# A change to a kernel

A Trainium2 kernel in Tile for eight cores. Each change is traced through the code before it is run; then its result is given, and at the end why.

## The inputs

From the reference program:

~~~python
kernel_name = 'mk_seq_preln_d1_jaxref_r8_412ad1'
_drawn_inputs = setup_float32
def setup_float32(seed: int=0):
    np.random.seed(seed)
    _w = jnp.asarray
    def _L0_attn_setup():
        import jax, jax.numpy as jnp
        import numpy as np
        HIDDEN = 256
        N_HEADS = 16
        HEAD_DIM = HIDDEN // N_HEADS
        def rotate_half(x):
            x1, x2 = jnp.split(x, 2, axis=-1)
            return jnp.concatenate([-x2, x1], axis=-1)
        key = jax.random.key(0)
        k0, k1, k2, k3, k4 = jax.random.split(key, 5)
        B, S = (1, 256)
        scale = 1.0 / np.sqrt(HIDDEN)
        return {'hidden_states': jax.random.normal(k0, (B, S, HIDDEN), dtype=jnp.float32), 'Wq': jax.random.normal(k1, (HIDDEN, HIDDEN), dtype=jnp.float32) * scale, 'Wk': jax.random.normal(k2, (HIDDEN, HIDDEN), dtype=jnp.float32) * scale, 'Wv': jax.random.normal(k3, (HIDDEN, HIDDEN), dtype=jnp.float32) * scale, 'Wo': jax.random.normal(k4, (HIDDEN, HIDDEN), dtype=jnp.float32) * scale, 'gate': jnp.zeros((1, N_HEADS, 1, 1), dtype=jnp.float32)}
    _L0_attn_in = _L0_attn_setup()
    def _L0_ffn_setup():
        import jax, jax.numpy as jnp
        import numpy as np
        B, S, H, F, E, K = (2, 128, 256, 688, 8, 2)
        key = jax.random.key(0)
        k0, k1, k2, k3, k4 = jax.random.split(key, 5)
        x = jax.random.normal(k0, (B, S, H), dtype=jnp.float32)
        router_w = jax.random.normal(k1, (E, H), dtype=jnp.float32) * 0.02
        gate_w = jax.random.normal(k2, (E, F, H), dtype=jnp.float32) * 0.02
        up_w = jax.random.normal(k3, (E, F, H), dtype=jnp.float32) * 0.02
        down_w = jax.random.normal(k4, (E, H, F), dtype=jnp.float32) * 0.02
        return {'x': x, 'router_w': router_w, 'gate_w': gate_w, 'up_w': up_w, 'down_w': down_w}
    _L0_ffn_in = _L0_ffn_setup()
    _d = {'L0_attn_hidden_states': _L0_attn_in['hidden_states'], 'L0_attn_Wq': _L0_attn_in['Wq'], 'L0_attn_Wk': _L0_attn_in['Wk'], 'L0_attn_Wv': _L0_attn_in['Wv'], 'L0_attn_Wo': _L0_attn_in['Wo'], 'L0_attn_gate': _L0_attn_in['gate'], 'L0_ffn_router_w': _L0_ffn_in['router_w'], 'L0_ffn_gate_w': _L0_ffn_in['gate_w'], 'L0_ffn_up_w': _L0_ffn_in['up_w'], 'L0_ffn_down_w': _L0_ffn_in['down_w']}
    _x0 = _d['L0_attn_hidden_states']
    _d['L0_attn_hidden_states'] = jax.random.normal(jax.random.fold_in(jax.random.key(0), 1), (1, 1024, 256), dtype=_x0.dtype)
    del _x0
    return _d
def setup_float32(seed=0):
    import zlib
    import numpy as np
    out = dict(_drawn_inputs(seed))
    spreads = {'L0_attn_gate': (0.0, 0.8)}
    factors = {'L0_ffn_router_w': 3.276,
     'L0_ffn_gate_w': 2.879,
     'L0_ffn_up_w': 2.855,
     'L0_ffn_down_w': 2.86}
    for name, (base, spread) in spreads.items():
        noise = np.random.default_rng([zlib.crc32(name.encode()), seed]).standard_normal(out[name].shape)
        drawn = base * np.exp(spread * noise) if base else spread * noise
        out[name] = jnp.asarray(drawn.astype(out[name].dtype))
    for name, factor in factors.items():
        out[name] = (out[name] * factor).astype(out[name].dtype)
    return out
def setup_inputs():
    return {k: jnp.asarray(v).astype(jnp.bfloat16) for k, v in setup_float32(0).items()}
~~~

## The kernel

This version passes the check below.

~~~python
import ml_dtypes
import numpy as np
import concourse.bass as bass
import concourse.tile as tile
from concourse import mybir
F32 = mybir.dt.float32
BF = mybir.dt.bfloat16
ALU = mybir.AluOpType
AF = mybir.ActivationFunctionType
CORES = ("core_a", "core_b", "hbm")
GROUPS = [list(range(8))]
S, H, NH, HD, E, FF = 1024, 256, 16, 16, 8, 688
T = 128
NCH = 6
CH = [128] * 5 + [48]
CAP = 64
def input_shard_spec():
    return {
        "L0_attn_hidden_states": (None, CORES, None),
        "L0_ffn_gate_w": (CORES, None, None),
        "L0_ffn_up_w": (CORES, None, None),
        "L0_ffn_down_w": (CORES, None, None),
    }
def _rope_table():
    inv = (1.0 / np.float32(10000.0) ** (np.arange(0, H, 2, dtype=np.float32) / np.float32(H))).astype(np.float32)
    t = np.arange(S, dtype=np.float32)
    fr = (t[:, None] * inv[None, :]).astype(np.float32).astype(np.float64)
    c, s = np.cos(fr).T, np.sin(fr).T
    tab = np.stack([c, -s, s], axis=1)
    tab = tab.reshape(128, 3, 8, T).transpose(2, 0, 1, 3)
    return np.ascontiguousarray(tab).astype(ml_dtypes.bfloat16)
def _const_table():
    p = np.arange(128)
    ident = np.eye(128)
    mask8 = (p[:, None] // HD == np.arange(8)[None, :]).astype(np.float64)
    mask4 = ((p[:, None] // HD) % 4 == np.arange(4)[None, :]).astype(np.float64)
    z = np.zeros((128, 4))
    return np.concatenate([ident, mask8, mask4, z], axis=1).astype(ml_dtypes.bfloat16)
def _slot_table():
    p = np.arange(128)
    tri = (p[:, None] < p[None, :]).astype(np.float64) - 256.0 * np.eye(128)
    iota = np.broadcast_to(np.arange(CAP) - 256.0, (128, CAP))
    return np.concatenate([tri, iota], axis=1).astype(ml_dtypes.bfloat16)
def kernel(tc: tile.TileContext, ins: dict, outs: list) -> None:
    nc = tc.nc
    x_d = ins["L0_attn_hidden_states"]
    out_d = outs[0]
    rope_d = nc.inline_tensor(_rope_table(), name="rope_tab")
    slot_d = nc.inline_tensor(_slot_table(), name="slot_tab")
    cst_d = nc.inline_tensor(_const_table(), name="cst_tab")
    with tc.sbuf_pool(name="sb", bufs=1) as sp, tc.sbuf_pool(name="wk", bufs=2) as wk, tc.psum_pool(name="ps", bufs=1) as pp:
        def mtile(name, shape=(128, 512), dt=F32):
            return pp.tile(list(shape), dt, tag="m", bufs=4, name=name)
        gw, uw, dw = ins["L0_ffn_gate_w"], ins["L0_ffn_up_w"], ins["L0_ffn_down_w"]
        wn = {n: sp.tile([128, 2, H], BF, name=f"wn_{n}") for n in "qkvo"}
        xt = sp.tile([128, H], BF, name="xt")
        cst = sp.tile([128, 144], BF, name="cst")
        rope = sp.tile([128, 3, T], BF, name="rope")
        gate = sp.tile([128, NH], BF, name="gate")
        gn = sp.tile([128, NCH, H], BF, name="gn")
        un = sp.tile([128, NCH, H], BF, name="un")
        dn = sp.tile([128, 2, FF], BF, name="dn")
        rw_n = sp.tile([8, H], BF, name="rw_n")
        slot = sp.tile([128, 128 + CAP], BF, name="slot")
        def wload(eng, n):
            eng.dma_start(out=wn[n][:], in_=ins[f"L0_attn_W{n}"].rearrange("(a p) h -> p a h", p=128))
        nc.scalar.dma_start(out=cst[:], in_=cst_d[:])
        nc.sync.dma_start(out=xt[:], in_=x_d[0])
        wload(nc.sync, "k")
        wload(nc.scalar, "q")
        wload(nc.scalar, "v")
        nc.scalar.dma_start(out=gate[:], in_=ins["L0_attn_gate"].rearrange("a h b c -> a (h b c)").to_broadcast([128, NH]))
        pid = nc.sync.partition_id()
        nc.sync.dma_start(out=rope[:], in_=rope_d[bass.ds(pid, 1)].rearrange("a p c t -> (a p) c t"))
        for t_, d_ in ((gn, gw), (un, uw)):
            nc.sync.dma_start(out=t_[:, 0:5], in_=d_[0, 0:640].rearrange("(c p) h -> p c h", p=128))
            nc.sync.dma_start(out=t_[0:48, 5], in_=d_[0, 640:688])
        nc.sync.dma_start(out=dn[:], in_=dw[0].rearrange("(a p) f -> p a f", p=128))
        def late_loads():
            nc.vector.memset(wn["o"][:, 0, 0:1], 0.0)
            wload(nc.sync, "o")
            nc.sync.dma_start(out=rw_n[:], in_=ins["L0_ffn_router_w"][:, :])
            nc.sync.dma_start(out=slot[:], in_=slot_d[:])
        ident = cst[:, 0:128]
        mask8 = cst[:, 128:136]
        zz = sp.tile([128, 512], BF, name="zz")
        nc.vector.memset(zz[:], 0.0)
        mask = sp.tile([128, 4, T], BF, name="mask")
        tab = sp.tile([128, 4], F32, name="tab")
        nc.vector.memset(tab[:, 0:2], 0.0)
        nc.vector.memset(tab[:, 2:3], -0.5)
        nc.scalar.activation(out=tab[:, 1:2], in_=tab[:, 0:1], func=AF.Exp)
        va = sp.tile([128, NH, 17], BF, name="va")
        nc.vector.memset(va[:, :, 16:17], 1.0)
        kt_all = [sp.tile([128, 8, T], BF, name=f"kt_all{j}") for j in range(2)]
        va_all = sp.tile([128, 8, NH * 17], BF, name="va_all")
        mb_all = sp.tile([128, 8, 34], BF, name="mb_all")
        pw = [4 * CH[c] + H for c in range(NCH)]
        w_all = [sp.tile([128, 8, pw[c]], BF, name=f"w_all{c}") for c in range(NCH)]
        o_all = sp.tile([128, 8, H], BF, name="o_all")
        shared = [t[:] for t in kt_all + [va_all, mb_all] + w_all + [o_all]]
        def stats(src, tag, between=None):
            st = wk.tile([128, 6], F32, name=f"st{tag}")
            mv = wk.tile([128, 2], F32, name=f"mv{tag}")
            ve = wk.tile([128, 1], F32, name=f"ve{tag}")
            r = sp.tile([128, 1], F32, name=f"r{tag}")
            nc.vector.bn_stats(out=st[:], in_=src)
            nc.vector.bn_aggr(out=mv[:], in_=st[:])
            nc.vector.tensor_scalar(out=ve[:], in0=mv[:, 1:2], scalar1=1e-5, scalar2=None, op0=ALU.add)
            nc.gpsimd.tensor_tensor(out=r[:], in0=ve[:], in1=tab[:, 2:3], op=ALU.pow)
            return mv, r
        with tc.collective(replica_groups=GROUPS, shared_outs=shared, sems=11) as cc:
            sem_i = [0]
            def gather(dst, src):
                s = cc.sems[sem_i[0]]
                sem_i[0] += 1
                inc = cc.remote_dma_broadcast_einops(dst[:], src, remote_sem=s, repeat="R p f -> S p R f")
                cc.wait_inc(s, inc, acquire=[dst[:]])
            order = tc.manual_schedule(engines={mybir.EngineType.PE, mybir.EngineType.Activation, mybir.EngineType.DVE, mybir.EngineType.Pool})
            order.__enter__()
            xn = sp.tile([128, H], BF, name="xn")
            wbox = [mtile("wps")[:, 0:512]]
            def warm(n, cols=512):
                for _ in range(n):
                    nc.tensor.matmul(wbox[0][:, 0:cols], lhsT=zz[:, 0:128], rhs=zz[:, 0:cols], start=wbox[0].shape[1] == 512, stop=True, skip_group_check=True)
            mv1, r1 = stats(xt[:], "a")
            nc.vector.tensor_copy(mask[:], cst[:, 136:140].unsqueeze(2).to_broadcast([128, 4, T]))
            nc.vector.tensor_scalar(out=xn[:], in0=xt[:], scalar1=mv1[:, 0:1], scalar2=r1[:], op0=ALU.subtract, op1=ALU.mult)
            warm(6)
            wT = {}
            def wtrans(n, eng):
                ps = mtile(f"wt_{n}", (128, 1024), BF)
                for a in range(2):
                    for k in range(2):
                        nc.tensor.transpose(ps[:, k * 256 + a * 128 : k * 256 + a * 128 + 128], wn[n][:, a, k * 128 : (k + 1) * 128], ident)
                t = sp.tile([128, 2, H], BF, name=f"wT_{n}")
                nc.scalar.copy(t[:].rearrange("p k o -> p (k o)"), ps[:, 0:512])
                wT[n] = t
            wtrans("k", nc.scalar)
            wtrans("q", nc.scalar)
            gc = sp.tile([128, NH], F32, name="gc")
            ge = sp.tile([128, NH], F32, name="ge")
            nc.vector.tensor_scalar(out=gc[:], in0=gate[:], scalar1=-80.0, scalar2=None, op0=ALU.max)
            nc.scalar.activation(out=ge[:], in_=gc[:], func=AF.Exp, scale=-1.0)
            xp = mtile("xp", (128, 1024), BF)
            for k in range(2):
                nc.tensor.transpose(xp[:, k * 128 : (k + 1) * 128], xn[:, k * 128 : (k + 1) * 128], ident)
            xT = sp.tile([128, 2, T], BF, name="xT")
            nc.vector.tensor_copy(xT[:].rearrange("p k t -> p (k t)"), xp[:, 0:256])
            wtrans("v", nc.scalar)
            def proj(n):
                ps = mtile(f"pr_{n}")
                for j in range(2):
                    for k in range(2):
                        nc.tensor.matmul(ps[:, j * 128 : (j + 1) * 128], lhsT=wT[n][:, k, j * 128 : (j + 1) * 128], rhs=xT[:, k, :], start=(k == 0), stop=(k == 1))
                return ps[:, 0:256].rearrange("p (j t) -> p j t", j=2)
            rot = {n: sp.tile([128, 2, T], BF, name=f"rot{n}") for n in "kq"}
            def rotary(ps, n, j):
                t1 = wk.tile([128, T], BF, name=f"rt1{n}")
                t2 = wk.tile([128, T], BF, name=f"rt2{n}")
                nc.vector.tensor_tensor(out=t1[:], in0=ps[:, j], in1=rope[:, 0], op=ALU.mult)
                nc.vector.tensor_tensor(out=t2[:], in0=ps[:, 1 - j], in1=rope[:, 1 + j], op=ALU.mult)
                nc.vector.tensor_tensor(out=rot[n][:, j], in0=t1[:], in1=t2[:], op=ALU.add)
            qd = [sp.tile([128, 4, T], BF, name=f"qd{j}") for j in range(2)]
            def qmask(j):
                nc.vector.tensor_tensor(out=qd[j][:], in0=rot["q"][:, j : j + 1].to_broadcast([128, 4, T]), in1=mask[:], op=ALU.mult)
            kT, qT = rot["k"], rot["q"]
            def elu_pre(src, n):
                m = wk.tile([128, 2, T], BF, name=f"em{n}")
                f = wk.tile([128, 2, T], BF, name=f"ef{n}")
                nc.vector.tensor_scalar(out=m[:], in0=src[:], scalar1=0.0, scalar2=None, op0=ALU.min)
                nc.vector.tensor_scalar(out=f[:], in0=src[:], scalar1=0.0, scalar2=None, op0=ALU.max)
                return m, f
            def elu_exp(m, n):
                ex = wk.tile([128, 2, T], BF, name=f"ee{n}")
                nc.scalar.activation(out=ex[:], in_=m[:], func=AF.Exp)
                return ex
            def elu_add(f, ex, n):
                o = sp.tile([128, 2, T], BF, name=f"elu{n}")
                nc.vector.tensor_tensor(out=o[:], in0=f[:], in1=ex[:], op=ALU.add)
                return o
            kps = proj("k")
            qps = proj("q")
            vps = mtile("vps")
            for k in range(2):
                nc.tensor.matmul(vps[:, 0:256], lhsT=xT[:, k, :], rhs=wT["v"][:, k, :], start=(k == 0), stop=(k == 1))
            rotary(kps, "k", 0)
            gather(kt_all[0], kT[:, 0])
            late_loads()
            nc.scalar.copy(va[:, :, 0:16], vps[:, 0:256].rearrange("p (h d) -> p h d", h=NH))
            gather(va_all, va[:].rearrange("p h d -> p (h d)"))
            rotary(qps, "q", 0)
            qmask(0)
            rotary(kps, "k", 1)
            gather(kt_all[1], kT[:, 1])
            km, kfl = elu_pre(kT, "k")
            ke = elu_exp(km, "k")
            def piece_ops(c):
                f = CH[c]
                box = {}
                def first():
                    box["ps"] = mtile(f"wp{c}", (128, 1024), BF)
                def tr(i, k):
                    if not box:
                        first()
                    t_ = (gn, un)[i]
                    nc.tensor.transpose(box["ps"][:, (2 * i + k) * f : (2 * i + k + 1) * f], t_[0:f, c, k * 128 : (k + 1) * 128], ident[0:f, 0:f])
                def trd(a):
                    nc.tensor.transpose(box["ps"][0:f, 4 * f + a * 128 : 4 * f + (a + 1) * 128], dn[:, a, c * 128 : c * 128 + f], ident)
                def fin():
                    ps = box["ps"]
                    t = sp.tile([128, pw[c]], BF, name=f"wpc{c}")
                    if f == 128:
                        nc.vector.tensor_copy(t[:], ps[:, 0 : pw[c]])
                    else:
                        nc.vector.memset(t[:, 4 * f :], 0.0)
                        nc.vector.tensor_copy(t[:, 0 : 4 * f], ps[:, 0 : 4 * f])
                        nc.vector.tensor_copy(t[0:f, 4 * f :], ps[0:f, 4 * f : 4 * f + H])
                    gather(w_all[c], t[:])
                ops = [(lambda i=i, k=k: tr(i, k)) for i in range(2) for k in range(2)] + [lambda: trd(0)]
                ops.append(lambda: (trd(1), fin()))
                return ops
            def attend_s(n):
                r, j = n % 8, n // 8
                sc = pp.tile([128, 1024], F32, tag="sc", bufs=2, name="sc")
                for a in range(2):
                    nc.tensor.matmul(sc[:, a * 512 : (a + 1) * 512], lhsT=kt_all[j][a * 64 : a * 64 + 64, r, :], rhs=qd[j][a * 64 : a * 64 + 64].rearrange("p i t -> p (i t)"), start=True, stop=True)
                return sc
            def attend_pv(n, p):
                r, j = n % 8, n // 8
                for i in range(8):
                    h = 8 * j + i
                    nc.tensor.matmul(pv[:, h * 17 : (h + 1) * 17], lhsT=p[:, i, :], rhs=va_all[:, r, h * 17 : (h + 1) * 17], start=(n == 0 and i == 0), stop=(r == 7), skip_group_check=True)
            def lin_a():
                kfp = mtile("kfp", (128, 1024), BF)
                for j in range(2):
                    nc.tensor.transpose(kfp[:, j * 128 : (j + 1) * 128], feats["k"][:, j], ident)
                nc.vector.tensor_copy(kft[:], kfp[:, 0:256])
            def lin_b():
                mps = mtile("mps")
                for j in range(2):
                    nc.tensor.matmul(mps[:, j * 136 : (j + 1) * 136], lhsT=kft[:, j * 128 : (j + 1) * 128], rhs=va[:, 8 * j : 8 * j + 8, :].rearrange("p h d -> p (h d)"), start=True, stop=True)
                mbt = wk.tile([128, 2, 8, 17], F32, name="mbt", bufs=1)
                mbc = sp.tile([128, 2, 17], BF, name="mbc")
                for j in range(2):
                    nc.vector.tensor_tensor(
                        out=mbt[:, j],
                        in0=mps[:, j * 136 : (j + 1) * 136].rearrange("p (h d) -> p h d", h=8),
                        in1=mask8.unsqueeze(2).to_broadcast([128, 8, 17]),
                        op=ALU.mult,
                    )
                with nc.allow_low_precision("one term of each sum is not zero"):
                    nc.vector.tensor_reduce(out=mbc[:], in_=mbt[:].rearrange("p j h d -> p j d h"), op=ALU.add, axis=mybir.AxisListType.X)
                gather(mb_all, mbc[:].rearrange("p j d -> p (j d)"))
            def lin_c():
                ms = wk.tile([128, 2, 17], F32, name="ms", bufs=1)
                nc.vector.tensor_reduce(out=ms[:].rearrange("p j d -> p (j d)"), in_=mb_all[:].rearrange("p r f -> p f r"), op=ALU.add, axis=mybir.AxisListType.X)
                for j in range(2):
                    nc.vector.tensor_tensor(out=mbx[:, j], in0=ms[:, j : j + 1].to_broadcast([128, 8, 17]), in1=mask8.unsqueeze(2).to_broadcast([128, 8, 17]), op=ALU.mult)
            def lin_d():
                mo = mtile("mo")
                for j in range(2):
                    nc.tensor.matmul(mo[:, j * 136 : (j + 1) * 136], lhsT=feats["q"][:, j], rhs=mbx[:, j].rearrange("p h d -> p (h d)"), start=True, stop=True)
                mo3 = mo[:, 0:272].rearrange("p (h d) -> p h d", h=NH)
                rm = wk.tile([128, NH], F32, name="rm", bufs=1)
                ra = wk.tile([128, NH], F32, name="ra", bufs=1)
                nc.vector.reciprocal(rm[:].unsqueeze(2), mo3[:, :, 16:17])
                nc.vector.tensor_tensor(out=ra[:], in0=rm[:], in1=gs[:], op=ALU.mult)
                nc.vector.tensor_tensor(out=am[:], in0=mo3[:, :, 0:16], in1=ra[:].unsqueeze(2).to_broadcast([128, NH, 16]), op=ALU.mult)
            def lin_e():
                ps = mtile("ctm", (128, 1024), BF)
                for j in range(2):
                    nc.tensor.transpose(ps[:, j * 128 : (j + 1) * 128], am[:].rearrange("p h d -> p (h d)")[:, j * 128 : (j + 1) * 128], ident)
                nc.vector.tensor_copy(cTm[:].rearrange("p j t -> p (j t)"), ps[:, 0:256])
            def lin_f():
                x1 = late["x1"] = mtile("x1")
                nc.tensor.matmul(x1[:, 0:256], lhsT=ident, rhs=xt[:], start=True, stop=False)
                for j in range(2):
                    nc.tensor.matmul(x1[:, 0:256], lhsT=cTm[:, j], rhs=wT["o"][:, j, :], start=False, stop=False)
            def gate_math():
                nc.vector.tensor_scalar(out=gp[:], in0=ge[:], scalar1=1.0, scalar2=None, op0=ALU.add)
                nc.vector.reciprocal(gs[:], gp[:])
                nc.vector.tensor_tensor(out=og[:], in0=ge[:], in1=gs[:], op=ALU.mult)
                ogm = wk.tile([128, 2, 8], F32, name="ogm", bufs=1)
                nc.vector.tensor_tensor(out=ogm[:], in0=og[:].rearrange("p (j h) -> p j h", j=2), in1=mask8.unsqueeze(1).to_broadcast([128, 2, 8]), op=ALU.mult)
                nc.vector.tensor_reduce(out=ogf[:], in_=ogm[:], op=ALU.add, axis=mybir.AxisListType.X)
            def comb_a(j):
                pv3 = pv[:, 0:272].rearrange("p (h d) -> p h d", h=NH)[:, 8 * j : 8 * j + 8]
                rp = wk.tile([128, 8], F32, name="rp")
                nc.vector.reciprocal(rp[:].unsqueeze(2), pv3[:, :, 16:17])
                nc.vector.tensor_tensor(out=ap_[j][:], in0=pv3[:, :, 0:16], in1=rp[:].unsqueeze(2).to_broadcast([128, 8, 16]), op=ALU.mult)
            def comb_b(j):
                ps = mtile("ctp", (128, 1024), BF)
                nc.tensor.transpose(ps[:, 0:128], ap_[j][:].rearrange("p h d -> p (h d)"), ident)
                nc.vector.tensor_copy(cTp[j][:], ps[:, 0:128])
            def comb_c(j):
                nc.tensor.matmul(late["x1"][:, 0:256], lhsT=cTp[j][:], rhs=wog[:, j, :], start=False, stop=(j == 1))
            gp = sp.tile([128, NH], F32, name="gp")
            gs = sp.tile([128, NH], F32, name="gs")
            og = sp.tile([128, NH], F32, name="og")
            ogf = sp.tile([128, 2], F32, name="ogf")
            kft = sp.tile([128, 256], BF, name="kft")
            mbx = sp.tile([128, 2, 8, 17], BF, name="mbx")
            am = sp.tile([128, NH, 16], BF, name="am")
            cTm = sp.tile([128, 2, T], BF, name="cTm")
            ap_ = [sp.tile([128, 8, 16], BF, name=f"ap{j}") for j in range(2)]
            cTp = [sp.tile([128, T], BF, name=f"cTp{j}") for j in range(2)]
            wog = sp.tile([128, 2, H], BF, name="wog")
            late = {}
            feats = {}
            def wo_ops():
                box = {}
                def tr(a, k):
                    if not box:
                        box["ps"] = mtile("wt_o", (128, 1024), BF)
                    nc.tensor.transpose(box["ps"][:, k * 256 + a * 128 : k * 256 + a * 128 + 128], wn["o"][:, a, k * 128 : (k + 1) * 128], ident)
                def rt():
                    for k in range(2):
                        nc.tensor.transpose(box["ps"][:, 512 + k * 8 : 512 + (k + 1) * 8], rwc[:, k * 128 : (k + 1) * 128], ident[0:8, 0:8])
                    t = sp.tile([128, 528], BF, name="wT_o")
                    nc.vector.tensor_copy(t[:], box["ps"][:, 0:528])
                    wT["o"] = t[:, 0:512].rearrange("p (k o) -> p k o", k=2)
                    wT["r"] = t[:, 512:528].rearrange("p (k e) -> p k e", k=2)
                    for j in range(2):
                        nc.vector.tensor_scalar(out=wog[:, j], in0=wT["o"][:, j], scalar1=ogf[:, j : j + 1], scalar2=None, op0=ALU.mult)
                def center():
                    st = wk.tile([8, 6], F32, name="strw", bufs=1)
                    mv = wk.tile([8, 2], F32, name="mvrw", bufs=1)
                    nc.vector.bn_stats(out=st[:], in_=rw_n[:])
                    nc.vector.bn_aggr(out=mv[:], in_=st[:])
                    nc.vector.tensor_scalar(out=rwc[:], in0=rw_n[:], scalar1=mv[:, 0:1], scalar2=None, op0=ALU.subtract)
                rwc = sp.tile([8, H], BF, name="rwc")
                center()
                return [(lambda a=a, k=k: tr(a, k)) for a in range(2) for k in range(2)] + [rt]
            pv = mtile("pv")
            warm(5)
            for op in piece_ops(0):
                op()
            scs = {0: attend_s(0), 1: attend_s(1)}
            wbox[0] = pv[:, 384:512]
            feats["k"] = elu_add(kfl, ke, "k")
            rotary(qps, "q", 1)
            qmask(1)
            qm, qfl = elu_pre(qT, "q")
            gate_math()
            fill = [lin_a] + piece_ops(1)
            fill[4:4] = [lin_b]
            fill += piece_ops(2) + wo_ops()
            p3, p4, p5 = piece_ops(3), piece_ops(4), piece_ops(5)
            fill += p3 + [lin_c] + p4[:2] + [lin_d] + p4[2:4] + [lin_e] + p4[4:] + [lin_f]
            fill += [lambda: comb_a(0)] + p5[:3] + [lambda: comb_b(0)] + p5[3:] + [lambda: comb_c(0)]
            def filler(k):
                for _ in range(k):
                    if fill:
                        fill.pop(0)()
                    else:
                        warm(1, 128)
            for n in range(16):
                p = wk.tile([128, 8, T], BF, name="p", bufs=3)
                nc.scalar.activation(out=p[:].rearrange("p h t -> p (h t)"), in_=scs.pop(n)[:], func=AF.Exp, scale=0.25)
                if n == 2:
                    qe = elu_exp(qm, "q")
                    feats["q"] = elu_add(qfl, qe, "q")
                if n == 0:
                    filler(3)
                    warm(2, 128)
                if n + 2 < 16:
                    scs[n + 2] = attend_s(n + 2)
                if n < 2:
                    filler(3)
                attend_pv(n, p)
                if n > 0:
                    filler(3 if n < 15 else len(fill))
            nc.scalar.activation(out=tab[:, 1:2], in_=tab[:, 0:1], func=AF.Silu)
            comb_a(1)
            warm(4, 128)
            comb_b(1)
            warm(2, 128)
            comb_c(1)
            x1 = late["x1"]
            lg = mtile("lg")
            wbox[0] = lg[:, 256:384]
            x1b = sp.tile([128, H], BF, name="x1b")
            nc.scalar.copy(x1b[:], x1[:, 0:256])
            mv2, r2 = stats(x1[:, 0:256], "b")
            warm(4, 128)
            xp2 = mtile("xp2", (128, 1024), BF)
            for k in range(2):
                nc.tensor.transpose(xp2[:, k * 128 : (k + 1) * 128], x1b[:, k * 128 : (k + 1) * 128], ident)
            x1T = sp.tile([128, 2, T], BF, name="x1T")
            nc.vector.tensor_copy(x1T[:].rearrange("p k t -> p (k t)"), xp2[:, 0:256])
            acc = sp.tile([128, H], F32, name="acc")
            nc.scalar.copy(acc[:], x1[:, 0:256])
            warm(2, 128)
            for k in range(2):
                nc.tensor.matmul(lg[:, 0:8], lhsT=x1T[:, k, :], rhs=wT["r"][:, k, :], start=(k == 0), stop=(k == 1))
            warm(6, 128)
            mx = wk.tile([128, 8], F32, name="mx")
            nc.vector.max(out=mx[:], in_=lg[:, 0:8])
            sel = sp.tile([128, 8], BF, name="sel")
            nc.vector.tensor_scalar(out=sel[:], in0=lg[:, 0:8], scalar1=mx[:, 1:2], scalar2=None, op0=ALU.is_ge)
            nc.tensor.matmul(lg[:, 16:24], lhsT=slot[:, 0:128], rhs=sel[:], start=False, stop=True, skip_group_check=True)
            xn2 = sp.tile([128, H], BF, name="xn2")
            nc.vector.tensor_scalar(out=xn2[:], in0=x1b[:], scalar1=mv2[:, 0:1], scalar2=r2[:], op0=ALU.subtract, op1=ALU.mult)
            warm(5, 128)
            oh = sp.tile([128, E, CAP], BF, name="oh")
            xg_ps = pp.tile([128, 2, 512], F32, tag="sc", bufs=2, name="xg_ps")
            xg = [sp.tile([128, 2, 4, CAP], BF, name=f"xg{hf}") for hf in range(2)]
            for hf in range(2):
                es = slice(4 * hf, 4 * hf + 4)
                nc.vector.tensor_tensor(out=oh[:, es], in0=slot[:, 128 : 128 + CAP].unsqueeze(1).to_broadcast([128, 4, CAP]), in1=lg[:, 16 + 4 * hf : 20 + 4 * hf].unsqueeze(2).to_broadcast([128, 4, CAP]), op=ALU.is_equal)
            for hf in range(2):
                es = slice(4 * hf, 4 * hf + 4)
                for k in range(2):
                    nc.tensor.matmul(xg_ps[:, hf, k * 256 : (k + 1) * 256], lhsT=xn2[:, k * 128 : (k + 1) * 128], rhs=oh[:, es].rearrange("p e s -> p (e s)"), start=True, stop=True)
                if hf == 0:
                    nc.scalar.copy(xg[hf][:].rearrange("p k e s -> p (k e s)"), xg_ps[:, hf])
                else:
                    nc.vector.tensor_copy(xg[hf][:].rearrange("p k e s -> p (k e s)"), xg_ps[:, hf])
            def weights():
                nbr = wk.tile([128, 1], F32, name="nbr")
                nb = wk.tile([128, 1], F32, name="nb")
                nc.vector.tensor_scalar(out=nb[:], in0=mx[:, 0:1], scalar1=mx[:, 1:2], scalar2=-0.5, op0=ALU.add, op1=ALU.mult)
                nc.vector.tensor_tensor(out=nbr[:], in0=nb[:], in1=r2[:], op=ALU.mult)
                th = wk.tile([128, 8], F32, name="th")
                nc.scalar.activation(out=th[:], in_=lg[:, 0:8], func=AF.Tanh, bias=nbr[:], scale=r2[:])
                t5 = wk.tile([128, 8], F32, name="t5")
                nc.vector.tensor_scalar(out=t5[:], in0=th[:], scalar1=0.5, scalar2=0.5, op0=ALU.mult, op1=ALU.add)
                nc.vector.tensor_tensor(out=cw[:], in0=sel[:], in1=t5[:], op=ALU.mult)
                nc.vector.tensor_tensor(out=ohc[:], in0=oh[:], in1=cw[:].unsqueeze(2).to_broadcast([128, E, CAP]), op=ALU.mult)
            def weights_T():
                ps = lgT[:]
                for i in range(4):
                    nc.tensor.transpose(ps[:, i * 128 : (i + 1) * 128], ohc[:, 2 * i : 2 * i + 2].rearrange("p e s -> p (e s)"), ident)
                nc.scalar.copy(ohT[:].rearrange("p i t -> p (i t)"), ps[:, 0:512])
            cw = sp.tile([128, 8], F32, name="cw")
            ohc = sp.tile([128, E, CAP], BF, name="ohc")
            ohT = sp.tile([128, 4, T], BF, name="ohT")
            y = pp.tile([128, 4, H], F32, tag="sc", bufs=2, name="y")
            hh = {}
            def gate_up(c):
                f = CH[c]
                g = mtile("g")
                u = mtile("u")
                for i, t_ in enumerate((g, u)):
                    for e in range(E):
                        for k in range(2):
                            nc.tensor.matmul(t_[0:f, e * CAP : (e + 1) * CAP], lhsT=w_all[c][:, e, (2 * i + k) * f : (2 * i + k + 1) * f], rhs=xg[e // 4][:, k, e % 4, :], start=(k == 0), stop=(k == 1))
                sg = wk.tile([128, 512], BF, name="sg", bufs=3)
                nc.scalar.activation(out=sg[0:f], in_=g[0:f], func=AF.Silu)
                hh[c] = wk.tile([128, E, CAP], BF, name="hh", bufs=3)
                nc.vector.tensor_tensor(out=hh[c][0:f].rearrange("p e t -> p (e t)"), in0=sg[0:f], in1=u[0:f], op=ALU.mult)
            def down(c):
                f = CH[c]
                for e in range(E):
                    lo = (e % 2) * CAP
                    nc.tensor.matmul(y[lo : lo + CAP, e // 2], lhsT=hh[c][0:f, e, :], rhs=w_all[c][0:f, e, 4 * f : 4 * f + H], start=(c == 0 and e % 4 < 2), stop=(c == NCH - 1), skip_group_check=True)
            for c in range(NCH):
                gate_up(c)
                if c == 0:
                    weights()
                if c > 0:
                    down(c - 1)
                if c == 2:
                    lgT = mtile("lgT", (128, 1024), BF)
                    weights_T()
            down(NCH - 1)
            ysb = [sp.tile([128, 2, H], BF, name=f"ysb{i}") for i in range(2)]
            nc.scalar.copy(ysb[0][:], y[:, 0:2])
            nc.vector.tensor_copy(ysb[1][:], y[:, 2:4])
            fin = mtile("fin")
            for i in range(4):
                nc.tensor.matmul(fin[:, 0:256], lhsT=ohT[:, i], rhs=ysb[i // 2][:, i % 2], start=(i == 0), stop=(i == 3))
            ob = sp.tile([128, H], BF, name="ob")
            nc.vector.tensor_tensor(out=ob[:], in0=fin[:, 0:256], in1=acc[:], op=ALU.add)
            order.__exit__(None, None, None)
            gather(o_all, ob[:])
        ov = out_d[0].rearrange("(r p) f -> p r f", p=128)
        nc.sync.dma_start(out=ov[:, 0:4], in_=o_all[:, 0:4])
        nc.scalar.dma_start(out=ov[:, 4:8], in_=o_all[:, 4:8])
~~~

## The check

Each version is built for the chip and then run in the instruction-level simulator with its race detector on. The run must end, and the outputs must be finite and agree with the reference within bounds. A version can fail by a data race, a semaphore race, a deadlock, NaN or inf, wrong values, a read of memory that it has not written, or a refusal by the build. The simulator fills memory that was never written with NaN and refuses most reads of bytes that still belong to an earlier tile. Tile gives a tile its slot at its first write; tiles of one tag take their slots in the order in which the code first writes them, while other ready work may be reordered; a deadlock over slots is found when the kernel is built.

## Change 1, to the kernel above

~~~diff
--- before.py
+++ after.py
@@ -122,7 +122,7 @@
             wbox = [mtile("wps")[:, 0:512]]
             def warm(n, cols=512):
                 for _ in range(n):
-                    nc.tensor.matmul(wbox[0][:, 0:cols], lhsT=zz[:, 0:128], rhs=zz[:, 0:cols], start=wbox[0].shape[1] == 512, stop=True, skip_group_check=True)
+                    nc.tensor.matmul(wbox[0][:, 0:cols], lhsT=zz[:, 0:128], rhs=zz[:, 0:cols], start=True, stop=True)
             mv1, r1 = stats(xt[:], "a")
             nc.vector.tensor_copy(mask[:], cst[:, 136:140].unsqueeze(2).to_broadcast([128, 4, T]))
             nc.vector.tensor_scalar(out=xn[:], in0=xt[:], scalar1=mv1[:, 0:1], scalar2=r1[:], op0=ALU.subtract, op1=ALU.mult)
@@ -189,6 +189,8 @@
             late_loads()
             nc.scalar.copy(va[:, :, 0:16], vps[:, 0:256].rearrange("p (h d) -> p h d", h=NH))
             gather(va_all, va[:].rearrange("p h d -> p (h d)"))
+            qsb = sp.tile([128, 2, T], BF, name="qsb")
+            nc.scalar.copy(qsb[:].rearrange("p j t -> p (j t)"), qps.rearrange("p j t -> p (j t)"))
             rotary(qps, "q", 0)
             qmask(0)
             rotary(kps, "k", 1)
@@ -273,10 +275,11 @@
                     nc.tensor.transpose(ps[:, j * 128 : (j + 1) * 128], am[:].rearrange("p h d -> p (h d)")[:, j * 128 : (j + 1) * 128], ident)
                 nc.vector.tensor_copy(cTm[:].rearrange("p j t -> p (j t)"), ps[:, 0:256])
             def lin_f():
-                x1 = late["x1"] = mtile("x1")
-                nc.tensor.matmul(x1[:, 0:256], lhsT=ident, rhs=xt[:], start=True, stop=False)
-                for j in range(2):
-                    nc.tensor.matmul(x1[:, 0:256], lhsT=cTm[:, j], rhs=wT["o"][:, j, :], start=False, stop=False)
+                for d in range(2):
+                    x1 = late[f"x1{d}"] = mtile(f"x1{d}")
+                    nc.tensor.matmul(x1[:, 0:256], lhsT=ident, rhs=xt[:], start=True, stop=False)
+                    for j in range(2):
+                        nc.tensor.matmul(x1[:, 0:256], lhsT=cTm[:, j], rhs=wT["o"][:, j, :], start=False, stop=False)
             def gate_math():
                 nc.vector.tensor_scalar(out=gp[:], in0=ge[:], scalar1=1.0, scalar2=None, op0=ALU.add)
                 nc.vector.reciprocal(gs[:], gp[:])
@@ -294,7 +297,8 @@
                 nc.tensor.transpose(ps[:, 0:128], ap_[j][:].rearrange("p h d -> p (h d)"), ident)
                 nc.vector.tensor_copy(cTp[j][:], ps[:, 0:128])
             def comb_c(j):
-                nc.tensor.matmul(late["x1"][:, 0:256], lhsT=cTp[j][:], rhs=wog[:, j, :], start=False, stop=(j == 1))
+                for d in range(2):
+                    nc.tensor.matmul(late[f"x1{d}"][:, 0:256], lhsT=cTp[j][:], rhs=wog[:, j, :], start=False, stop=(j == 1))
             gp = sp.tile([128, NH], F32, name="gp")
             gs = sp.tile([128, NH], F32, name="gs")
             og = sp.tile([128, NH], F32, name="og")
@@ -308,6 +312,13 @@
             wog = sp.tile([128, 2, H], BF, name="wog")
             late = {}
             feats = {}
+            rwc = sp.tile([8, H], BF, name="rwc")
+            def center():
+                st = wk.tile([8, 6], F32, name="strw", bufs=1)
+                mv = wk.tile([8, 2], F32, name="mvrw", bufs=1)
+                nc.vector.bn_stats(out=st[:], in_=rw_n[:])
+                nc.vector.bn_aggr(out=mv[:], in_=st[:])
+                nc.vector.tensor_scalar(out=rwc[:], in0=rw_n[:], scalar1=mv[:, 0:1], scalar2=None, op0=ALU.subtract)
             def wo_ops():
                 box = {}
                 def tr(a, k):
@@ -323,32 +334,24 @@
                     wT["r"] = t[:, 512:528].rearrange("p (k e) -> p k e", k=2)
                     for j in range(2):
                         nc.vector.tensor_scalar(out=wog[:, j], in0=wT["o"][:, j], scalar1=ogf[:, j : j + 1], scalar2=None, op0=ALU.mult)
-                def center():
-                    st = wk.tile([8, 6], F32, name="strw", bufs=1)
-                    mv = wk.tile([8, 2], F32, name="mvrw", bufs=1)
-                    nc.vector.bn_stats(out=st[:], in_=rw_n[:])
-                    nc.vector.bn_aggr(out=mv[:], in_=st[:])
-                    nc.vector.tensor_scalar(out=rwc[:], in0=rw_n[:], scalar1=mv[:, 0:1], scalar2=None, op0=ALU.subtract)
-                rwc = sp.tile([8, H], BF, name="rwc")
-                center()
                 return [(lambda a=a, k=k: tr(a, k)) for a in range(2) for k in range(2)] + [rt]
             pv = mtile("pv")
             warm(5)
             for op in piece_ops(0):
                 op()
             scs = {0: attend_s(0), 1: attend_s(1)}
-            wbox[0] = pv[:, 384:512]
             feats["k"] = elu_add(kfl, ke, "k")
-            rotary(qps, "q", 1)
-            qmask(1)
-            qm, qfl = elu_pre(qT, "q")
-            gate_math()
-            fill = [lin_a] + piece_ops(1)
-            fill[4:4] = [lin_b]
-            fill += piece_ops(2) + wo_ops()
-            p3, p4, p5 = piece_ops(3), piece_ops(4), piece_ops(5)
-            fill += p3 + [lin_c] + p4[:2] + [lin_d] + p4[2:4] + [lin_e] + p4[4:] + [lin_f]
-            fill += [lambda: comb_a(0)] + p5[:3] + [lambda: comb_b(0)] + p5[3:] + [lambda: comb_c(0)]
+            def q_second():
+                rotary(qsb, "q", 1)
+                qmask(1)
+            def q_feat():
+                late["qm"] = elu_pre(qT, "q")
+            fill = piece_ops(1)
+            p2, p3, p4, p5 = (piece_ops(c) for c in range(2, NCH))
+            fill += [lin_a] + p2[:3] + [lin_b] + p2[3:] + [q_second]
+            fill += p3[:3] + [q_feat, gate_math] + p3[3:] + [center] + wo_ops()
+            fill += [lin_c] + p4[:3] + [lin_d] + p4[3:] + [lin_e]
+            fill += [lambda: comb_a(0)] + p5[:3] + [lin_f, lambda: comb_b(0)] + p5[3:] + [lambda: comb_c(0)]
             def filler(k):
                 for _ in range(k):
                     if fill:
@@ -358,12 +361,12 @@
             for n in range(16):
                 p = wk.tile([128, 8, T], BF, name="p", bufs=3)
                 nc.scalar.activation(out=p[:].rearrange("p h t -> p (h t)"), in_=scs.pop(n)[:], func=AF.Exp, scale=0.25)
-                if n == 2:
+                if n == 9:
+                    qm, qfl = late["qm"]
                     qe = elu_exp(qm, "q")
                     feats["q"] = elu_add(qfl, qe, "q")
                 if n == 0:
                     filler(3)
-                    warm(2, 128)
                 if n + 2 < 16:
                     scs[n + 2] = attend_s(n + 2)
                 if n < 2:
@@ -372,58 +375,61 @@
                 if n > 0:
                     filler(3 if n < 15 else len(fill))
             nc.scalar.activation(out=tab[:, 1:2], in_=tab[:, 0:1], func=AF.Silu)
+            wbox[0] = pp.tile([128, 1024], F32, tag="sc", bufs=2, name="wps2")[:, 0:512]
             comb_a(1)
-            warm(4, 128)
+            warm(4, 256)
             comb_b(1)
-            warm(2, 128)
+            warm(2, 256)
             comb_c(1)
-            x1 = late["x1"]
-            lg = mtile("lg")
-            wbox[0] = lg[:, 256:384]
+            x1, x1c = late["x10"], late["x11"]
             x1b = sp.tile([128, H], BF, name="x1b")
-            nc.scalar.copy(x1b[:], x1[:, 0:256])
+            nc.scalar.copy(x1b[:], x1c[:, 0:256])
             mv2, r2 = stats(x1[:, 0:256], "b")
-            warm(4, 128)
+            warm(4, 256)
             xp2 = mtile("xp2", (128, 1024), BF)
             for k in range(2):
                 nc.tensor.transpose(xp2[:, k * 128 : (k + 1) * 128], x1b[:, k * 128 : (k + 1) * 128], ident)
             x1T = sp.tile([128, 2, T], BF, name="x1T")
             nc.vector.tensor_copy(x1T[:].rearrange("p k t -> p (k t)"), xp2[:, 0:256])
             acc = sp.tile([128, H], F32, name="acc")
-            nc.scalar.copy(acc[:], x1[:, 0:256])
-            warm(2, 128)
+            nc.scalar.copy(acc[:], x1c[:, 0:256])
+            warm(4, 256)
+            lg = mtile("lg")
             for k in range(2):
                 nc.tensor.matmul(lg[:, 0:8], lhsT=x1T[:, k, :], rhs=wT["r"][:, k, :], start=(k == 0), stop=(k == 1))
-            warm(6, 128)
+            warm(4, 256)
             mx = wk.tile([128, 8], F32, name="mx")
             nc.vector.max(out=mx[:], in_=lg[:, 0:8])
             sel = sp.tile([128, 8], BF, name="sel")
             nc.vector.tensor_scalar(out=sel[:], in0=lg[:, 0:8], scalar1=mx[:, 1:2], scalar2=None, op0=ALU.is_ge)
-            nc.tensor.matmul(lg[:, 16:24], lhsT=slot[:, 0:128], rhs=sel[:], start=False, stop=True, skip_group_check=True)
+            ps_ = mtile("pos")
+            nc.tensor.matmul(ps_[:, 0:8], lhsT=slot[:, 0:128], rhs=sel[:], start=True, stop=True)
+            lgs = sp.tile([128, 8], F32, name="lgs")
+            nc.vector.tensor_copy(lgs[:], lg[:, 0:8])
             xn2 = sp.tile([128, H], BF, name="xn2")
             nc.vector.tensor_scalar(out=xn2[:], in0=x1b[:], scalar1=mv2[:, 0:1], scalar2=r2[:], op0=ALU.subtract, op1=ALU.mult)
-            warm(5, 128)
+            warm(4, 256)
             oh = sp.tile([128, E, CAP], BF, name="oh")
-            xg_ps = pp.tile([128, 2, 512], F32, tag="sc", bufs=2, name="xg_ps")
+            xg_ps = [mtile(f"xg_ps{hf}") for hf in range(2)]
             xg = [sp.tile([128, 2, 4, CAP], BF, name=f"xg{hf}") for hf in range(2)]
             for hf in range(2):
                 es = slice(4 * hf, 4 * hf + 4)
-                nc.vector.tensor_tensor(out=oh[:, es], in0=slot[:, 128 : 128 + CAP].unsqueeze(1).to_broadcast([128, 4, CAP]), in1=lg[:, 16 + 4 * hf : 20 + 4 * hf].unsqueeze(2).to_broadcast([128, 4, CAP]), op=ALU.is_equal)
+                nc.vector.tensor_tensor(out=oh[:, es], in0=slot[:, 128 : 128 + CAP].unsqueeze(1).to_broadcast([128, 4, CAP]), in1=ps_[:, 4 * hf : 4 + 4 * hf].unsqueeze(2).to_broadcast([128, 4, CAP]), op=ALU.is_equal)
             for hf in range(2):
                 es = slice(4 * hf, 4 * hf + 4)
                 for k in range(2):
-                    nc.tensor.matmul(xg_ps[:, hf, k * 256 : (k + 1) * 256], lhsT=xn2[:, k * 128 : (k + 1) * 128], rhs=oh[:, es].rearrange("p e s -> p (e s)"), start=True, stop=True)
+                    nc.tensor.matmul(xg_ps[hf][:, k * 256 : (k + 1) * 256], lhsT=xn2[:, k * 128 : (k + 1) * 128], rhs=oh[:, es].rearrange("p e s -> p (e s)"), start=True, stop=True)
                 if hf == 0:
-                    nc.scalar.copy(xg[hf][:].rearrange("p k e s -> p (k e s)"), xg_ps[:, hf])
+                    nc.scalar.copy(xg[hf][:].rearrange("p k e s -> p (k e s)"), xg_ps[hf][:])
                 else:
-                    nc.vector.tensor_copy(xg[hf][:].rearrange("p k e s -> p (k e s)"), xg_ps[:, hf])
+                    nc.vector.tensor_copy(xg[hf][:].rearrange("p k e s -> p (k e s)"), xg_ps[hf][:])
             def weights():
                 nbr = wk.tile([128, 1], F32, name="nbr")
                 nb = wk.tile([128, 1], F32, name="nb")
                 nc.vector.tensor_scalar(out=nb[:], in0=mx[:, 0:1], scalar1=mx[:, 1:2], scalar2=-0.5, op0=ALU.add, op1=ALU.mult)
                 nc.vector.tensor_tensor(out=nbr[:], in0=nb[:], in1=r2[:], op=ALU.mult)
                 th = wk.tile([128, 8], F32, name="th")
-                nc.scalar.activation(out=th[:], in_=lg[:, 0:8], func=AF.Tanh, bias=nbr[:], scale=r2[:])
+                nc.scalar.activation(out=th[:], in_=lgs[:], func=AF.Tanh, bias=nbr[:], scale=r2[:])
                 t5 = wk.tile([128, 8], F32, name="t5")
                 nc.vector.tensor_scalar(out=t5[:], in0=th[:], scalar1=0.5, scalar2=0.5, op0=ALU.mult, op1=ALU.add)
                 nc.vector.tensor_tensor(out=cw[:], in0=sel[:], in1=t5[:], op=ALU.mult)
@@ -436,7 +442,7 @@
             cw = sp.tile([128, 8], F32, name="cw")
             ohc = sp.tile([128, E, CAP], BF, name="ohc")
             ohT = sp.tile([128, 4, T], BF, name="ohT")
-            y = pp.tile([128, 4, H], F32, tag="sc", bufs=2, name="y")
+            y = [pp.tile([128, 4, H], F32, tag="sc", bufs=2, name=f"y{i}") for i in range(2)]
             hh = {}
             def gate_up(c):
                 f = CH[c]
@@ -454,7 +460,7 @@
                 f = CH[c]
                 for e in range(E):
                     lo = (e % 2) * CAP
-                    nc.tensor.matmul(y[lo : lo + CAP, e // 2], lhsT=hh[c][0:f, e, :], rhs=w_all[c][0:f, e, 4 * f : 4 * f + H], start=(c == 0 and e % 4 < 2), stop=(c == NCH - 1), skip_group_check=True)
+                    nc.tensor.matmul(y[e // 4][lo : lo + CAP, (e // 2) % 2], lhsT=hh[c][0:f, e, :], rhs=w_all[c][0:f, e, 4 * f : 4 * f + H], start=(c == 0 and e % 4 < 2), stop=(c == NCH - 1), skip_group_check=True)
             for c in range(NCH):
                 gate_up(c)
                 if c == 0:
@@ -466,8 +472,8 @@
                     weights_T()
             down(NCH - 1)
             ysb = [sp.tile([128, 2, H], BF, name=f"ysb{i}") for i in range(2)]
-            nc.scalar.copy(ysb[0][:], y[:, 0:2])
-            nc.vector.tensor_copy(ysb[1][:], y[:, 2:4])
+            nc.scalar.copy(ysb[0][:], y[0][:, 0:2])
+            nc.vector.tensor_copy(ysb[1][:], y[1][:, 0:2])
             fin = mtile("fin")
             for i in range(4):
                 nc.tensor.matmul(fin[:, 0:256], lhsT=ohT[:, i], rhs=ysb[i // 2][:, i % 2], start=(i == 0), stop=(i == 3))
~~~

### Trace

1. The hunks, in order.
 - `warm` always uses `start=True, stop=True` and drops the group-check skip. It writes whatever bank `wbox[0]` names.
 - New SBUF tile `qsb` (512 B per partition) is filled by ScalarE from `qps` (tag `m`).
 - `lin_f` makes two tag-`m` tiles, `x10` and `x11`, and `comb_c` adds to both.
 - `center` and `rwc` move out of `wo_ops`, and `center` becomes a fill item.
 - `wbox[0] = pv[:, 384:512]` is removed. `fill` is rebuilt with `q_second` and `q_feat`, and `qe` moves from n=2 to n=9.
 - After the loop, `wps2` takes a slot of tag `sc`. Warm counts and widths change, and `x11` feeds `x1b` and `acc`.
 - `lg` is created later, and new tiles `pos` and `lgs` appear. `xg_ps` becomes two tag-`m` tiles and `y` becomes two tag-`sc` tiles.

2. PSUM budget. Tag `m` has `bufs=4`, and each tile is 2 KiB, one bank. Tag `sc` has `bufs=2`, and its slot is 4 KiB, two banks. Together they take 8 banks, all of PSUM by the Trainium skill's page "PSUM — Partial Sum Buffer". Splitting `y` into two `[128, 4, H]` F32 tiles keeps 4 KiB each, so the pool does not grow. What needs checking is how many tag-`m` tiles are live at once, since `manual_schedule` lists PE, Activation, DVE and Pool, which fixes their order as written.

3. `qsb`: who writes it before it is read? `nc.scalar.copy(qsb[:]..., qps...)` covers all 256 columns, and `rotary(qsb, "q", 1)` reads it later through a Tile dependency. ScalarE may read PSUM and write bf16 to SBUF. The remaining reader of `qps` is `rotary(qps, "q", 0)`, ahead of the loop, so its bank frees early. This closes.

4. Length of `fill`. Each `piece_ops` gives 6 items and `wo_ops` gives 5.
 - items 0-5: piece 1.
 - items 6-14: `lin_a`, p2[:3], `lin_b`, p2[3:], `q_second` (item 14).
 - items 15-28: p3[:3], `q_feat` (18), `gate_math` (19), p3[3:], `center` (23), `wo_ops` (24-28).
 - items 29-37: `lin_c`, p4[:3], `lin_d` (33), p4[3:], `lin_e` (37).
 - items 38-47: `comb_a(0)` (38), p5[:3] (39-41), `lin_f` (42), `comb_b(0)` (43), p5[3:] (44-46), `comb_c(0)` (47).
 Total 48.

5. Consumption. n=0 runs `filler(3)` twice: items 0-5. n=1 also runs it twice: 6-11. n=2 takes 12-14, n=4 takes 18-20, n=9 takes 33-35, n=10 takes 36-38, n=11 takes 39-41, n=12 takes 42-44 and n=13 takes 45-47. At n=14 the list is empty, so three `warm(1, 128)` calls run. At n=15 `len(fill)` is 0.

6. Do the moved producers come in time? `attend_s(8)` is the first reader of `qd[1]` and is written at n=6. `q_second` runs at n=2. `q_feat` runs at n=4, before `late["qm"]` is read at n=9. `feats["q"]` is set at n=9 ahead of that trip's filler, which holds `lin_d`. `gate_math` (19) precedes `rt` (28), which reads `ogf`, and `lin_d`, which reads `gs`. `center` (23) precedes the `rwc` transposes in item 28. All of these close.

7. Which tile do the n=14 warms write? `wbox[0]` is reassigned only after the loop, to `wps2`. So they write `wps`, first written by `warm(6)` near the top. `wps` therefore keeps one tag-`m` slot from the first warm through n=14. In the version before, its last writer was `warm(5)` ahead of the loop.

8. Is the middle of the loop still within four? `pv` is held from `attend_pv(0)` to `comb_a(1)`. At `lin_b` the live tiles are `wps`, `pv`, `wp2`, `mps`: four. At `lin_d` they are `wps`, `pv`, `wp4`, `mo`: four. `kfp`, `ctm` and `wt_o` are emptied by DVE copies that need no later PE instruction. These stretches fit, without a spare slot at their peaks.

9. Items 39-43, by hand. Item 39 runs `first()` for piece 5 and its transpose takes a slot for `wp5`. That tile still awaits PE transposes in items 44-46 and then the DVE copies. Live before item 42: `wps`, `pv`, `wp5`. `lin_f` with d=0 writes `x10`, filling the fourth slot. With d=1 it must write `x11`, a fifth tile.

10. Can another engine free one of the four before the first matmul into `x11`?
 - `wps`: its last accesses are PE matmuls at n=14.
 - `pv`: `attend_pv(13)` to `attend_pv(15)` on PE, then `comb_a(1)`.
 - `wp5`: `trd(0)` and `trd(1)` on PE, items 45 and 46, plus the fourth `tr` in item 44.
 - `x10`: `comb_c(0)` and `comb_c(1)` matmuls on PE, then the DVE stats.
 Every release needs a PE instruction placed after the one that is waiting. PE order is fixed inside `manual_schedule`, so no release can happen. It is a cycle over slots.

11. Does it depend on `wps` alone? Ignoring `wps`, `pv`, `wp5`, `x10` and `x11` fill the four slots at item 42. Item 43, `comb_b(0)`, then writes `ctp` with its transpose. `wp5` still awaits items 44-46, `pv` awaits later attention, and `x10` and `x11` await `comb_c`, whose operand `cTp[0]` itself comes from `ctp`. The same cycle arises one item later. The former kernel had `pv`, `wp5`, one `x1` and `ctp` here, exactly four, so the duplicated `x1` is a cause by itself.

12. The remaining places, briefly. `wps2` shares `sc` with `y0` and `y1`, and its last warm comes before `down(0)`. `lgs` copies `lg[:, 0:8]` before the Tanh reads it. `pos` is written with `start=True` over the 8 columns that the comparison reads. `x11` receives the same matmuls as `x10`. The warms' `start=True` now hits only whole dedicated banks, so it clears no other group's bits. Gathers still number 3 + 6 + 1 + 1 = 11, matching `sems=11`.

13. Weighing. The slot cycle at `lin_f` is certain on every schedule allowed by the fixed PE order, and a second one stands behind it at `comb_b(0)`. No operand looks illegal, and no value fault would be met earlier, because the build resolves slots before anything runs. The expected outcome is a deadlock over the four tag-`m` slots, found when the kernel is built.

Verdict before the run: it deadlocks (chance of passing: 3 in 100).

### Result

The version deadlocked.

~~~text
concourse.bass_interp.DeadlockException: Deadlock detected!
Tile x11_584 (needed by I-585, InstMatmult from kernel.py::280) is waiting for a slot of tag 'm' of pool 'ps' (bufs=4); all of that tag's slots are held by pv_269, wp5_563, wps_156, x10_580.
If the tiles on a line above must be live at the same time, raise bufs= for their tag or give some of them another tag.
Core 0, ins I-586, InstMatmult from kernel.py::282 deadlocked waiting for instruction I-585, InstMatmult from kernel.py::280 to start in instruction I-586
Core 0, ins I-587, InstMatmult from kernel.py::282 deadlocked waiting for instruction I-586, InstMatmult from kernel.py::282 to start in instruction I-587
Core 0, ins I-589, InstMatmult from kernel.py::297 deadlocked waiting for instruction I-585, InstMatmult from kernel.py::280 to start in instruction I-589
Core 0, ins I-589, InstMatmult from kernel.py::297 deadlocked waiting for instruction I-587, InstMatmult from kernel.py::282 to start in instruction I-589
Core 0, ins I-590, InstTensorCopy from kernel.py::298 deadlocked waiting for instruction I-589, InstMatmult from kernel.py::297 to complete in instruction I-590
Core 0, ins I-590, InstTensorCopy from kernel.py::298 deadlocked waiting for instruction I-585, InstMatmult from kernel.py::280 to start in instruction I-590
Core 0, ins I-591, InstMatmult from kernel.py::209 deadlocked waiting for instruction I-589, InstMatmult from kernel.py::297 to start in instruction I-591
Core 0, ins I-595, InstMatmult from kernel.py::229 deadlocked waiting for instruction I-591, InstMatmult from kernel.py::209 to start in instruction I-595
Core 0, ins I-596, InstMatmult from kernel.py::229 deadlocked waiting for instruction I-595, InstMatmult from kernel.py::229 to start in instruction I-596
Core 0, ins I-597, InstMatmult from kernel.py::235 deadlocked waiting for instruction I-596, InstMatmult from kernels/t
~~~

## Trying a fix

Steps 9 to 11 found this: `x11_584` needs a slot of tag `m`, and `pv_269`, `wp5_563`, `wps_156`, `x10_580` hold all four. This repair finishes `wp5` and empties `ctp` before `lin_f`; reordering `fill` also cures step 11's second cycle.

~~~diff
--- before.py
+++ after.py
@@ -352,5 +352,5 @@
             fill += p3[:3] + [q_feat, gate_math] + p3[3:] + [center] + wo_ops()
             fill += [lin_c] + p4[:3] + [lin_d] + p4[3:] + [lin_e]
-            fill += [lambda: comb_a(0)] + p5[:3] + [lin_f, lambda: comb_b(0)] + p5[3:] + [lambda: comb_c(0)]
+            fill += [lambda: comb_a(0)] + p5 + [lambda: comb_b(0), lin_f, lambda: comb_c(0)]
             def filler(k):
                 for _ in range(k):
~~~

Before `lin_f`, DVE copies release `wp5` and `ctp` without a later PE instruction, so only `wps`, `pv`, `x10`, `x11` remain: exactly four. The n=14 warms end `wps`, and `comb_a(1)` ends `pv`, before `ctp` returns. `fill` keeps 48 items. A hidden fault in the later PSUM tiles or the bf16 rounding of `qsb` is the remaining, smaller risk. Chance of passing: 88 in 100.

The patched version passed the check.

The run confirms that finishing piece 5 and emptying `ctp` before `lin_f` removes both slot cycles and that no later fault was hidden from the check; the patched version was not run on a chip. The patch cures the fault for the check. It gives up the placing of the piece-5 transposes on both sides of `lin_f` and `comb_b(0)`, but keeps the transposes themselves, both x1 copies and the separate warm tile. Emptying `ctp` before `lin_f` is needed only while `wps` still holds a slot. With `wps` released and piece 5 finished before `lin_f`, the tiles `pv`, `x10`, `x11` and `ctp` would be exactly four; that order was not run.

## Why change 1 failed

A tile of tag `m` takes its slot at its first write and keeps it through its last access, and PE order is fixed under `manual_schedule`. A first write on PE therefore cannot wait for a release that needs a later PE instruction. The slot rule comes from the stated check and the message. Before the change, `wbox[0] = pv[:, 384:512]` let `wps` go after `warm(5)`, and there was only one `x1`.

On a chip. The build stops while the instructions are being ordered, so no program exists and nothing reaches a chip.

The trace in hindsight. The forecast before the change was right. Steps 7, 9 and 10 decided it, and step 11's second cycle at `comb_b(0)` also counts correctly.

The piece, gather and fill counts (48 items, empty at n=14) recount correctly. The patched version keeps the `wps2`, `y0`, `y1`, `pos` and `lgs` lines that step 12 judged, and its pass bears them out in the simulator.

To carry over. When an accumulator is duplicated or a scratch tile's last write moves later under a fixed PE order, list the tag's live tiles at each first write. Where they already hold every slot, ask whether each possible release needs that write or an instruction behind it, also through another engine's fixed order; one release that does not is enough.
